# A change to a kernel

A Trainium2 kernel in raw Bass. Each change is traced through the code before it is run; then its result is given, and at the end why.

## The inputs

From the reference program:

~~~python
kernel_name = 'mk_cond_seq_d4_seqx_r4_fd4b12'
~~~

The reference program's inputs, by name, type and shape:

~~~text
x: float32 [8, 512, 256]
cond_256: float32 [8, 64]
L0_cond_attn_gamma_w: float32 [256, 64]
L0_cond_attn_beta_w: float32 [256, 64]
L0_cond_W_q: float32 [256, 256]
L0_cond_W_k: float32 [256, 256]
L0_cond_W_v: float32 [256, 256]
L0_cond_W_o: float32 [256, 256]
L0_cond_attn_alpha_w: float32 [256, 64]
L0_cond_ffn_gamma_w: float32 [256, 64]
L0_cond_ffn_beta_w: float32 [256, 64]
L0_cond_gate_w: float32 [1024, 256]
L0_cond_hidden_w: float32 [1024, 256]
L0_cond_out_w: float32 [256, 1024]
L0_cond_out_b: float32 [256]
L0_cond_ffn_alpha_w: float32 [256, 64]
L1_cond_norm_w: float32 [256, 64]
L1_cond_up_w: float32 [2048, 256]
L1_cond_down_w: float32 [256, 1024]
L2_cond_Wd: float32 [128, 256]
L2_cond_bd: float32 [128]
L2_cond_Wu: float32 [256, 128]
L2_cond_bu: float32 [256]
L2_cond_Wdd: float32 [32768, 64]
L2_cond_bdd: float32 [32768]
L2_cond_Wdu: float32 [32768, 64]
L2_cond_bdu: float32 [32768]
L3_cond_weight: float32 [256]
L3_cond_bias: float32 [256]
L3_cond_lin_w: float32 [256, 64]
L3_cond_lin_b: float32 [256]
~~~

## The kernel

This version passes the check below. Parts that the changes do not touch are left out, as marked.

~~~python
from contextlib import ExitStack
import numpy as np
import concourse.bass as bass
from concourse import mybir
F32 = mybir.dt.float32
F32R = mybir.dt.float32r
BF16 = mybir.dt.bfloat16
ALU = mybir.AluOpType
ACT = mybir.ActivationFunctionType
AX = mybir.AxisListType
P = 128
B, T, D = 8, 512, 256
HEADS, HD = 16, 16
NC = 64
FF = 1024
BN = 128
TT = T // P
KC = D // P
FC = FF // P
G = 4
NG = HEADS // G
STACKED = ((0, 0, 1, 1, 0, 2), (0, 1, 0, 1, 2, 0))
STACK = len(STACKED[0]) * HD
LEAD = 8
SOFTMAX_SCALE = 0.25
RMS_EPS, LN_EPS = 1e-6, 1e-5
DELTA_SCALE = 0.1
ROUND = 1.5 * 2.0 ** 23
HYPER = 2 * BN * D // 2
SLICE = HYPER // B
HN = 256
AG, AB, FG, FB, L1S = range(5)
NV = 5
R_ALPHA_A, R_ALPHA_F, R_ALPHA_F_B, R_L3 = range(4)
NR = 4
END = object()
class Mark:
    def __init__(self, counter, section, at):
        self.counter, self.section, self.at = counter, section, at
class Counter:
    def __init__(self, prog, sem, step):
        self.prog, self.sem, self.step, self.n, self.pre = prog, sem, step, 0, 0
    def mark(self):
        self.n += self.step
        return Mark(self, self.prog.section, self.n)
class Slot:
    def __init__(self, prog, name):
        self.name, self.free = name, []
        prog.slots.append(self)
class Section:
    def __init__(self, trips):
        self.trips, self.items, self.start, self.total, self.left = trips, {}, {}, {}, {}
class Engine:
    def __init__(self, prog, name, sem):
        self.prog, self.name = prog, name
        self.counter = Counter(prog, sem, 1)
        self.carrier = prog.carrier if name in ("pool", "sp") else None
    def __call__(self, fn, after=(), mark=None, carried=False):
        item = [fn, list(after), None, carried]
        self.prog.section.items.setdefault(self.name, []).append(item)
        self.last = item
        if mark is not None:
            item[2] = mark
            return mark.mark()
        return None
    def mark(self):
        if self.last[2] is None:
            self.last[2] = self.counter
            return self.counter.mark()
        return Mark(self.last[2], self.prog.section, self.last[2].n)
    def wait(self, *marks):
        self.prog.section.items.setdefault(self.name, []).append([None, list(marks), None, True])
    def play(self, e):
        for c in [self.counter] + [c for c in self.prog.counters if c.step != 1 and self.name == "sp"]:
            if c.pre:
                e.sem_inc(c.sem, c.pre)
        for section in self.prog.sections:
            items = section.items.get(self.name, [])
            if section.trips:
                for c, n in section.start.items():
                    if n:
                        e.wait_ge(c.sem, c.pre + n)
                if items:
                    with e.Fori(0, section.trips) as i:
                        self.play_items(e, items, section, i)
            else:
                self.play_items(e, items, section, None)
    def play_items(self, e, items, section, i):
        seen = {}
        for fn, marks, raised, carried in items:
            need = {}
            for m, back in [(m, 0) for m in marks if isinstance(m, Mark)] + [
# ... lines 93 to 103 left out
            for c, at in need.items():
                if at <= seen.get(c, -(10 ** 9)):
                    continue
                seen[c] = at
                e.wait_ge(c.sem, i * section.total[c] + (c.pre + at) if section.trips else c.pre + at)
                if section.trips and (self.carrier is not None or carried):
                    e.sem_inc(self.prog.carrier, 1)
# ... lines 111 to 114 left out
class Program:
    def __init__(self, nc, ctx):
        self.nc, self.ctx = nc, ctx
        self.slots, self.counters = [], []
        self.carrier = ctx.enter_context(nc.semaphore("carrier"))
        self.sections = [Section(0)]
        self.section = self.sections[0]
    def sem(self, name):
        return self.ctx.enter_context(self.nc.semaphore(name))
    def engine(self, name):
        e = Engine(self, name, self.sem(f"done_{name}"))
        self.counters.append(e.counter)
        return e
    def dma_counter(self, name):
        c = Counter(self, self.sem(f"dma_{name}"), 16)
        self.counters.append(c)
        return c
    def slot(self, name):
        return Slot(self, name)
    def loop(self, trips):
        s = Section(trips)
        s.start = {c: c.n for c in self.counters}
        self.sections.append(s)
        self.section = s
        for slot in self.slots:
            slot.free = [slot.name]
    def end_loop(self):
        s = self.section
        for c in self.counters:
            s.total[c] = c.n - s.start[c]
            c.n = s.start[c] + s.trips * s.total[c]
            c.pre = max(c.pre, s.total[c])
        for slot in self.slots:
            s.left[slot.name] = [m for m in slot.free if isinstance(m, Mark)]
        self.sections.append(Section(0))
        self.section = self.sections[-1]
        for slot in self.slots:
            slot.free = s.left[slot.name]
def weave(*flows):
    live = [[f[0], f[1], f[2] if len(f) > 2 else 10 ** 6] for f in flows]
    while live:
        for f in list(live):
            for _ in range(f[1]):
                if next(f[0], END) is END:
                    f[2] = 0
                    break
            f[2] -= 1
            if f[2] <= 0:
                live.remove(f)
def take(flow, n):
    for _ in range(n):
        next(flow, None)
def run(flow):
    for _ in flow:
        pass
def cond_seq(nc, x, cond_t, vec_t, row_t, wqk_t, wv_t, wo_t, wg_t, wh_t, wout_t, out_b, wup_t, wdown_t,
             hyper, wd_t, bdd_t, wu_t, bdu_t, bd, bu, lin_b, ln_w, ln_b, out):
    with ExitStack() as ctx:
        prog = Program(nc, ctx)
        pe, act, dve, pool, sp = (prog.engine(n) for n in ("pe", "act", "dve", "pool", "sp"))
        def dram(name, shape, dt):
            return nc.dram_tensor(name, shape, dt, kind="Internal").ap()
        qk_dram = dram("qk_parts", (2, 3, D, T), BF16)
        rows_dram = dram("rows", (B, NR * D), F32)
        hyper_dram = dram("hyper_out", (2 * B, HYPER), F32)
        mid_dram = dram("mid", (B, P, TT, D), F32)
        def sb(name, shape, dt=F32, on=ctx):
            return on.enter_context(nc.sbuf_tensor(name, shape, dt))
        psum = ctx.enter_context(nc.psum_tensor("psum", [P, 8, 512], F32))
        bank = [prog.slot(f"bank{k}") for k in range(8)]
        def mm(out_, lhs, rhs, start, stop, after=(), **kw):
            pe(lambda e, i: e.matmul(out_, lhs, rhs, start=start, stop=stop, **kw), after)
        def transpose(out_, in_, ident_, after=()):
            pe(lambda e, i: e.transpose(out_, in_, ident_), after)
        def activation(out_, in_, func, after=(), **kw):
            act(lambda e, i: e.activation(out_, in_, func, **kw), after)
            return act.mark()
        def copy(eng, out_, in_, after=()):
            if eng is act:
                return activation(out_, in_, ACT.Copy, after)
            eng(lambda e, i: e.tensor_copy(out_, in_), after)
            return eng.mark()
        def tt(eng, out_, a, b, op, after=()):
            eng(lambda e, i: e.tensor_tensor(out_, a, b, op), after)
            return eng.mark()
        def ts(eng, out_, a, s1, s2, op0, op1, after=()):
            eng(lambda e, i: e.tensor_scalar(out_, a, s1, s2, op0, op1), after)
            return eng.mark()
        def dma(counter, dst, src, after=()):
            def start(e, i):
                return e.dma_start(dst(i) if callable(dst) else dst, src(i) if callable(src) else src)
            return sp(start, after, mark=counter)
        def f32(ap):
            return ap.bitcast(F32)
        def fp32_terms(high, low, w_high, w_low):
            return ((high, w_high), (high, w_low), (low, w_high))
# ... lines 211 to 213 left out
        mhalf = sb("mhalf", [P, TT])
# ... lines 215 to 237 left out
        QS = sb("QS", [P, HEADS, T], BF16, big)
        KS = sb("KS", [P, HEADS, T], BF16, big)
        Hh = sb("Hh", [P, KC, T], F32R, big)
        Hl = sb("Hl", [P, KC, T], F32R, big)
        H = sb("H", [P, KC * T], F32, big)
        XN = H[:, :].rearrange("p (t d) -> p t d", t=TT)
        XA = sb("XA", [P, TT, D], F32, big)
        X1 = sb("X1", [P, TT, D], F32, big)
        VA = sb("VA", [P, TT, HEADS, 2 * HD], F32, big)
        MR = sb("MR", [3 * G, T], BF16, big)
        NM = sb("NM", [P, NG, TT, G], F32, big)
# ... lines 249 to 254 left out
        HW = sb("HW", [P, G * HN], F32, big)
        HO = sb("HO", [P, HN], F32, big)
        def split_pair(name, chunks, n):
            high = sb(name + "_high", [P, chunks, n], F32R, big)
            with ExitStack() as s:
                whole = sb(name + "_whole", [P, chunks, n], F32, s)
            return high, sb(name + "_low", [P, chunks, n], F32R, big), whole
# ... lines 262 to 268 left out
        WDN = sb("WDN", [P, FC, D], BF16, big)
        base = nc.sbuf_base
        with ExitStack() as s:
            PR = sb("PR", [P, 2, G, T], F32, s)
        with ExitStack() as s:
            Gh = sb("Gh", [P, KC, T], F32R, s)
            Gl = sb("Gl", [P, KC, T], F32R, s)
            QT = sb("QT", [P, 2, 3, T], BF16, s)
            QR = sb("QR", [P, T], F32, s)
        with ExitStack() as s:
            ROWV = sb("ROWV", [P, 4 * D], F32, s)
        with ExitStack() as s:
            HV = sb("HV", [P, 2, FF], F32, s)
            Q16 = sb("Q16", [P, 2, FF], BF16, s)
            QT16 = sb("QT16", [P, 2, FC, P], BF16, s)
        sb("hold_first", [P, 2 * G * T], F32, big)
        with ExitStack() as s:
            OA = sb("OA", [P, 2, T], F32, s)
            ON = sb("ON", [P, TT, D], F32, s)
            OTh = sb("OTh", [P, KC, T], F32R, s)
            OTl = sb("OTl", [P, KC, T], F32R, s)
        with ExitStack() as s:
            TAB = sb("TAB", [P, (NV + 3) * D], F32, s)
            DW = sb("DW", [P, FC * D], F32, s)
        with ExitStack() as s:
            SG = sb("SG", [P, 2, T], F32, s)
            PP = sb("PP", [P, 2, T], F32, s)
# ... lines 296 to 298 left out
        slot = {n: prog.slot(n) for n in
                ("QS", "KS", "H0", "H1", "Hparts", "Gparts", "QR", "XA", "X1", "VA", "MR", "NMp", "ss0", "ss1", "rms0", "rms1", "rec", "vec", "bc",
                 "HW", "HO", "QT0", "QT1", "PR0", "PR1", "HV0", "HV1", "Q160", "Q161", "QT160", "QT161",
                 "OA0", "OA1", "ON", "OT", "SG0", "SG1", "PP0", "PP1", "PX0", "PX1", "quant0", "quant1",
                 "qk_dram0", "qk_dram1")}
# ... lines 304 to 313 left out
        slot["XA_ready"] = dma(c_x, XA[:, :, :], x[0].rearrange("(t p) d -> p t d", p=P))
        def load_weights(name, whole, src, queue=sp):
            src = src.rearrange("(c p) n -> p c n", p=P)
            return queue(lambda e, i: e.dma_start(whole, src), mark=c_w[name])
        arrived = {"qk": load_weights("qk", WQK[:, :, :], wqk_t), "v": load_weights("v", WV[:, :, :], wv_t)}
        for n, v in enumerate((lin_b, ln_w, ln_b, out_b)):
            rowv_in = dma(c_rowv, ROWV[0:B, n * D:(n + 1) * D], v.partition_broadcast(B))
        def split_weights(name, high, low, whole, there, eng=dve):
            h2, l2, w2 = (w[:, :, :].rearrange("p c n -> p (c n)") for w in (high, low, whole))
            m_high = copy(act, h2, w2, [there])
            return tt(eng, l2, w2, f32(h2), ALU.subtract, [m_high])
# ... lines 325 to 343 left out
        bank[0].free = [m_v]
        slot["HO"].free = [m_tab, hyper_ready]
        def norm(th, src, src_ready, gamma, beta, banks, to="H"):
# ... lines 347 to 397 left out
        def load_vec(index, after):
            dve(lambda e, i: e.tensor_copy(vec[:, :], vecs[:, :, bass.ds(index(i), 1)].rearrange("p v o -> p (v o)")),
                after)
            return dve.mark()
        def next_batch(i):
            return 0 if i is None else (i + 1) % B
        def load_next():
            slot["XA_ready"] = dma(c_x, XA[:, :, :], lambda i: x[bass.ds(next_batch(i), 1)].rearrange("o (t p) d -> p (o t) d", p=P)
                        if i is not None else x[0].rearrange("(t p) d -> p t d", p=P), slot["XA"].free)
        def norm_next():
            mv = load_vec(next_batch, slot["vec"].free)
            act.wait(mv)
            halves = [norm(th, XA, [[slot["XA_ready"]]] * TT, AG, AB, (2 * th, 2 * th + 1)) for th in range(2)]
            for turn in range(5):
                for n in halves:
                    next(n)
                if turn == 1:
                    slot["XA"].free = [dve.mark()]
                yield
            slot["H_next"] = slot["H_tile"][TT - 1]
            slot["vec"].free = slot["vec_read"]
# ... lines 419 to 477 left out
        RING = (4, 5, 6)
        ring_at = [0]
        def ring():
            k = RING[ring_at[0] % len(RING)]
            ring_at[0] += 1
            return k
        def maxima(h, t, k, tiles=2):
            free = [m for b in range(tiles) for m in bank[k + b].free]
            for b in range(tiles):
                mm(psum[:, k + b, :], QS[0:STACK, h, (t + b) * P:(t + b + 1) * P], KS[0:STACK, h, :], True, True,
                   ([f"stacks{h // 8}"] if started[0] else slot[f"stacks{h // 8}"]) + free)
            m = pe.mark()
            out_ = NM[:, h // G, t:t + tiles, h % G]
            dve(lambda e, i: e.tensor_reduce(out_, psum[:, k:k + tiles, :], AX.X, ALU.max, negate=True), [m])
            r = dve.mark()
            for b in range(tiles):
                bank[k + b].free = [r]
            slot["nm"] = r
        def maxima_parts(g):
            m = copy(dve, NMp[:, :, 0, :], NM[:, g, :, :], [slot["nm"]] + slot["NMp"].free)
            yield
            m = tt(dve, NMr[:, :, :], NM[:, g, :, :], NMp[:, :, 0, :], ALU.subtract, [m])
            yield
            m = copy(dve, NMp[:, :, 1, :], NMr[:, :, :], [m])
            yield
            slot["parts"] = tt(dve, NMp[:, :, 2, :], NMr[:, :, :], NMp[:, :, 1, :], ALU.subtract, [m])
            yield
# ... lines 505 to 535 left out
        def attention():
            started[0] = True
            slot["mrow"] = {g: [f"mrow{g}"] for g in range(LEAD // G)}
            def products(g, kc, pr, ready):
                for j in range(G):
                    mm(psum[32 * j:32 * j + 32, 7, :], VA[:, kc, G * g + j, :], PR[:, pr, j, :], kc == 0, kc == TT - 1,
                       ready + (bank[7].free if kc == 0 else []) + ["V_ready"], tile_position=(0, 32 * j))
                m = pe.mark()
                slot[f"PR{pr}"].free = [m]
                return m
            def group_out(g, m):
                b = g % 2
                m = copy(act if g < 2 else dve, OA[:, b, :], psum[:, 7, :], [m] + slot[f"OA{b}"].free)
                bank[7].free = [m]
                return m
# ... lines 551 to 565 left out
            def scores(h, kc, pr, j):
                k = ring()
                mm(psum[:, k, :], KS[0:STACK + 3, h, kc * P:(kc + 1) * P], QS[0:STACK + 3, h, :], True, True,
                   [f"stacks{h // 8}"] + slot["mrow"][h // G] + bank[k].free)
                m = pe.mark()
                m = activation(PR[:, pr, j, :], psum[:, k, :], ACT.Exp, [m] + slot[f"PR{pr}"].free, scale=SOFTMAX_SCALE)
                bank[k].free = [m]
                return m
# ... lines 574 to 606 left out
            yield
        def attn_out(tb, ob):
            for c in range(KC):
                for t in range(TT):
# ... lines 611 to 644 left out
        def swiglu():
# ... lines 646 to 659 left out
            for f in range(FC):
                b = f % 2
                gb, hb = 2 * b, 2 * b + 1
                cols = slice(f * P, (f + 1) * P)
                marks = []
                pair = (((WGh, WGl), gb), ((WHh, WHl), hb))
                for n in range(2 if f == 0 else 1):
                    tok = slice(n * T // 2, (n + 1) * T // 2) if f == 0 else slice(0, T)
                    high, low = ([m[n], m[1]][f > 0] for m in (slot["H_high"], slot["H_tile"][1:3]))
                    for (wh, wl), bk in pair:
                        for kc in range(KC):
                            for w in (wh, wl):
                                mm(psum[:, bk, tok], w[:, kc, cols], Gh[:, kc, tok], kc == 0 and w is wh, False,
                                   high + bank[bk].free)
                    if f:
                        yield
                    for (wh, wl), bk in pair:
                        for kc in range(KC):
                            mm(psum[:, bk, tok], wh[:, kc, cols], Gl[:, kc, tok], False, kc == KC - 1, low)
                        marks.append(pe.mark())
                    if f == 0 and n == 0:
# ... lines 681 to 683 left out
                bank[gb].free = [m]
                m = tt(dve, PP[:, b, :], SG[:, b, :], psum[:, hb, :], ALU.mult, [m, marks[1]] + slot[f"PP{b}"].free)
                bank[hb].free = [m]
                slot[f"SG{b}"].free = [m]
                mh = activation(PPh[:, b, :], PP[:, b, :], ACT.Copy, [m] + slot[f"PX{b}"].free)
                yield
                ml = tt(dve, PPl[:, b, :], PP[:, b, :], f32(PPh[:, b, :]), ALU.subtract, [mh])
                slot[f"PP{b}"].free = [ml]
                if pend is not None:
# ... lines 693 to 698 left out
            for th in range(2):
                m = slot["halves"][th]
                al = bc[:, R_ALPHA_F:R_ALPHA_F + 1, :].broadcast_to([P, 2, D])
                dst = PP[:, th, :].rearrange("p (t d) -> p t d", t=2)
                m2 = tt(dve, dst, psum[:, 4 + th, :].rearrange("p (t d) -> p t d", t=2), al, ALU.mult,
                        [m] + slot[f"PP{th}"].free)
                bank[4 + th].free = [m2]
                x1 = X1[:, 2 * th:2 * th + 2, :]
                m2 = tt(dve, x1, x1, dst, ALU.add, [m2] + slot["X1_ready"])
                slot[f"PP{th}"].free = [m2]
                slot["X1_tile"][2 * th] = slot["X1_tile"][2 * th + 1] = [m2]
                yield
            slot["bc"].free = [m2]
        def geglu():
            pend = None
            def down(t, b, ready_):
                tb = psum[:, 4, :].bitcast(BF16)
                for f in range(FC):
                    transpose(tb[:, f * P:(f + 1) * P], Q16[:, b, f * P:(f + 1) * P], ident16[:, :],
                              ready_ + bank[4].free)
                m = pe.mark()
                slot[f"Q16{b}"].free = [m]
                m = copy(act, QT16[:, b, :, :].rearrange("p f t -> p (f t)"), tb, [m] + slot[f"QT16{b}"].free)
                bank[4].free = [m]
                return m
            def finish(t, b, ready_):
                for f in range(FC):
                    mm(psum[:, 5, 0:D], QT16[:, b, f, :], WDN[:, f, :], f == 0, f == FC - 1, ready_ + bank[5].free)
                m = pe.mark()
                slot[f"QT16{b}"].free = [m]
                dve(lambda e, i: e.scalar_tensor_tensor(out=X1[:, t, :], in0=psum[:, 5, 0:D], scalar=quant[:, b, 2:3],
                                                        in1=X1[:, t, :], op0=ALU.mult, op1=ALU.add), [m])
                m = dve.mark()
                bank[5].free = [m]
                slot[f"quant{b}"].free = [m]
                return m
            pair = 0
            last = older = None
            for t in range(TT):
                b = t % 2
                for hf in range(2):
                    gb, vb = 2 * (pair % 2), 2 * (pair % 2) + 1
                    pair += 1
                    marks = []
                    tok = slice(t * P, (t + 1) * P)
                    both = [(bk, slice(off + hf * 512, off + hf * 512 + 512)) for bk, off in ((gb, FF), (vb, 0))]
                    for bk, cols in both:
                        for kc in range(KC):
                            for w in (WUPh, WUPl):
                                mm(psum[:, bk, :], Hh[:, kc, tok], w[:, kc, cols], kc == 0 and w is WUPh, False,
                                   slot["H_high"][t // 2] + bank[bk].free)
                    for bk, cols in both:
                        for kc in range(KC):
                            mm(psum[:, bk, :], Hl[:, kc, tok], WUPh[:, kc, cols], False, kc == KC - 1, slot["H_tile"][t])
                        marks.append(pe.mark())
                    hv = HV[:, b, hf * 512:(hf + 1) * 512]
                    m = activation(hv, psum[:, gb, :], ACT.Gelu, [marks[0]] + slot[f"HV{b}"].free)
                    bank[gb].free = [m]
                    m = tt(dve, hv, hv, psum[:, vb, :], ALU.mult, [m, marks[1]])
                    bank[vb].free = [m]
                    dve(lambda e, i, b=b, hf=hf, hv=hv: e.tensor_reduce(
                        quant[:, b, 4 + hf:5 + hf], hv, AX.X, ALU.max, apply_absolute_value=True),
                        [m] + slot[f"quant{b}"].free)
                    if t == TT - 1 and hf == 1:
                        activation(spare[:, :], zero[:, :], ACT.Exp)
                    if hf == 0 and older is not None:
                        finish(*older)
                    if hf == 1 and last is not None:
                        older = (*last[0:2], [down(*last)])
                    yield
                hv = HV[:, b, :]
                m = tt(dve, quant[:, b, 0:1], quant[:, b, 4:5], quant[:, b, 5:6], ALU.max, [dve.mark()])
                m = ts(dve, quant[:, b, 1:2], quant[:, b, 0:1], 1e-5, 1.0 / 127.0, ALU.max, ALU.mult, [m])
                ts(dve, quant[:, b, 2:3], quant[:, b, 1:2], down_mean[:, :], None, ALU.mult, ALU.bypass, [m])
                dve(lambda e, i, b=b: e.reciprocal(quant[:, b, 3:4], quant[:, b, 1:2]))
                m = dve.mark()
                m2 = []
                free = slot[f"Q16{b}"].free + slot["QT_out"]
                cut = FF // 2 if t == TT - 1 else FF
                if cut < FF:
                    md = ts(dve, hv[:, cut:], hv[:, cut:], quant[:, b, 3:4], ROUND, ALU.mult, ALU.add, [m])
                    m2 = [ts(dve, Q16[:, b, cut:], hv[:, cut:], ROUND, None, ALU.subtract, ALU.bypass,
                             [md] + free)]
                m = activation(hv[:, 0:cut], hv[:, 0:cut], ACT.Identity, [m], scale=quant[:, b, 3:4], bias=rounds[:, 0:1])
                m = activation(Q16[:, b, 0:cut], hv[:, 0:cut], ACT.Identity, [m] + free,
                               scale=1.0, bias=rounds[:, 1:2])
                slot[f"HV{b}"].free = [m] + m2
                last = (t, b, [m] + m2)
            slot["Hparts"].free = [marks[1]]
            finish(*older)
            yield
            m = down(*last)
            yield
            m = finish(last[0], last[1], [m])
            there = dma(c_mid, lambda i: mid_dram[bass.ds(i, 1)].rearrange("o p t d -> (o p) t d"), X1[:, :, :], [m])
            slot["X1"].free = [there]
            yield
        def hyper_load(q):
            slot["HW_ready"] = [dma(c_hw, HW[:, :], lambda i: hyper[:, bass.ds(i * SLICE + q * G * HN, G * HN)],
                                    slot["HW"].free)]
        def hyper_slice(banks):
            quarters = SLICE // (G * HN)
            for q in range(quarters):
                bk = banks[q]
                for j in range(G):
                    mm(psum[32 * j:32 * j + 32, bk, 0:HN], hyper_lhs[:, :], HW[:, j * HN:(j + 1) * HN], True, True,
                       slot["HW_ready"] + bank[bk].free, tile_position=(0, 32 * j))
                m = pe.mark()
                slot["HW"].free = [m]
                if q + 1 < quarters:
                    hyper_load(q + 1)
                m = copy(act, HO[:, :], psum[:, bk, 0:HN], [m] + slot["HO"].free)
                bank[bk].free = [m]
                for j in range(G):
                    dma(c_ho, lambda i, q=q, j=j: hyper_dram[:, bass.ds(i * SLICE + (q * G + j) * HN, HN)],
                        HO[32 * j:32 * j + 2 * B, :], [m])
                slot["HO"].free = [Mark(c_ho, prog.section, c_ho.n)]
                yield
        slot["H_tile"] = [[] for _ in range(TT)]
# ... lines 818 to 820 left out
        for name, whole, src in (("o", WO[:, :, :], wo_t), ("gate", WG[:, :, :], wg_t), ("hidden", WH[:, :, :], wh_t),
                                 ("out", WOUT[:, :, :], wout_t), ("up", WUP[:, :, :], wup_t),
                                 ("down", DW[:, :].rearrange("p (c n) -> p c n", c=FC), wdown_t)):
            arrived[name] = load_weights(name, whole, src, pool)
        pe.wait(split_weights("qk", WQKh, WQKl, WQK, arrived["qk"]))
        pe.wait(split_weights("v", WVh, WVl, WV, arrived["v"]))
        run(qk_next(0, (2, 3)))
        run(qk_next(1, (2, 3)))
        run(v_next((4, 5)))
        rowv = ROWV[0:B, :]
        rows = X1[0:B, :, :].rearrange("p t d -> p (t d)")
        copy(dve, rows[:, 0:2 * D], psum[0:B, 6, 0:2 * D], [m_tab, rowv_in])
        tt(dve, rows[:, 2 * D:3 * D], psum[0:B, 6, D:2 * D], rowv[:, 3 * D:4 * D], ALU.mult)
        m_rows = tt(dve, rows[:, 3 * D:4 * D], psum[0:B, 7, 0:D], rowv[:, 0:D], ALU.add)
        bank[6].free = bank[7].free = [m_rows]
# ... lines 836 to 840 left out
        slot["X1"].free = [rows_there]
        sp.wait(rows_there)
        lead = maxima_lead(tuple(range(8)))
        pe.wait(ones_there, va_init)
        act.wait(m_rows)
        for name, high, low, whole in (("o", WOh, WOl, WO), ("gate", WGh, WGl, WG), ("hidden", WHh, WHl, WH),
                                       ("out", WOUTh, WOUTl, WOUT), ("up", WUPh, WUPl, WUP)):
            pe.wait(split_weights(name, high, low, whole, arrived[name], dve if name == "o" else pool))
            take(lead, 4)
        dve(lambda e, i: e.tensor_reduce(quant[:, 0, 0:1], DW[:, :], AX.X, ALU.add, apply_absolute_value=True),
# ... lines 851 to 855 left out
        bank[3].free = [m]
# ... lines 857 to 860 left out
        signs_ready = ts(dve, WDN[:, :, :].rearrange("p c n -> p (c n)"), DW[:, :], -1.0, None, ALU.max, ALU.bypass, [m])
        pe.wait(signs_ready)
        run(lead)
        prog.loop(B)
# ... lines 865 to 887 left out
        run(qk0)
        mv = load_vec(lambda i: i, slot["vec"].free)
        act.wait(mv)
        na, nb = (norm(th, X1, slot["X1_tile"], FG, FB, (2 * th, 2 * th + 1), "G") for th in range(2))
        take(fin, 1)
# ... lines 893 to 905 left out
        run(nv)
        m = tt(pool, X1[:, :, :], X1[:, :, :], bc[:, R_ALPHA_F_B:R_ALPHA_F_B + 1, :].broadcast_to([P, TT, D]), ALU.add,
               slot["rms1"].free)
        slot["X1_ready"] = [m]
        take(ffn, 5)
        weave((ffn, 1, 4 * FC - 8), (lead, 1, 4 * FC - 8))
        activation(spare[:, :], zero[:, :], ACT.Gelu)
        na, nb = (norm(th, X1, slot["X1_tile"], L1S, None, (2 * th, 2 * th + 1)) for th in range(2))
# ... lines 914 to 928 left out
        run(qk1)
        weave((l1, 1, 7), (lead, 1, 7))
        take(l1, 1)
        take(hyp, 1)
        take(lead, 3)
        take(l1, 1)
        run(lead)
        run(l1)
        slot["vec"].free = slot["vec_read"]
        for name in ("stacks0", "stacks1", "V_ready"):
            prog.section.left[name] = slot[name]
        for g in range(LEAD // G):
            prog.section.left[f"mrow{g}"] = slot["mrow"][g]
        prog.end_loop()
        big.close()
        x3 = [sb(f"x3_{k}", [P, TT, D]) for k in range(2)]
        xth = [sb(f"xth{k}", [P, KC, T], F32R) for k in range(2)]
        xtl = [sb(f"xtl{k}", [P, KC, T], F32R) for k in range(2)]
        raw = [sb(f"raw{k}", [P, 2, D]) for k in range(2)]
        wb = [sb(f"wb{k}", [P, 2, D]) for k in range(2)]
        wbh = [sb(f"wbh{k}", [P, 2, D], F32R) for k in range(2)]
        wbl = [sb(f"wbl{k}", [P, 2, D], F32R) for k in range(2)]
        dn = [sb(f"dn{k}", [P, T]) for k in range(2)]
        dnh = [sb(f"dnh{k}", [P, T], F32R) for k in range(2)]
        dnl = [sb(f"dnl{k}", [P, T], F32R) for k in range(2)]
        y = [sb(f"y{k}", [P, TT, D]) for k in range(2)]
        l3row = [sb(f"l3row{k}", [P, D]) for k in range(2)]
        stats = [sb(f"stats{k}", [P, TT, 6]) for k in range(2)]
        mv2 = [sb(f"mv{k}", [P, TT, 2]) for k in range(2)]
        rstd = [sb(f"rstd{k}", [P, 2, TT]) for k in range(2)]
        wbase = sb("wbase", [P, 2, D])
        wbias = sb("wbias", [P, 2, D])
        bd_col = sb("bd_col", [P, 1])
        bu_bc = sb("bu_bc", [P, D])
        w2_bc = sb("w2_bc", [P, D])
        c_in2 = prog.dma_counter("in2")
        c_x3 = [prog.dma_counter(f"x3_{k}") for k in range(2)]
        c_y = [prog.dma_counter(f"y_{k}") for k in range(2)]
        names2 = [f"{n}{k}" for n in ("x3", "xt", "raw", "wb", "wbp", "dn", "dnp", "y", "l3", "st") for k in range(2)]
        s2 = {n: prog.slot("t_" + n) for n in names2}
        everything = [Mark(c, prog.sections[0], c.n) for c in prog.counters if c.n]
        for e in (pe, act, dve, pool, sp):
            e.wait(*everything)
        dma(c_in2, wbase[:, 0, :].rearrange("p (c n) -> p c n", c=KC), wd_t.rearrange("(c p) n -> p c n", p=P))
        dma(c_in2, wbase[:, 1, :], wu_t)
        dma(c_in2, wbias[:, 0, :].rearrange("p (c n) -> p c n", c=KC), bdd_t.rearrange("(c p) n -> p c n", p=P))
        dma(c_in2, wbias[:, 1, :], bdu_t)
        dma(c_in2, bd_col[:, :], bd.rearrange("(p o) -> p o", o=1))
        dma(c_in2, bu_bc[:, :], bu.partition_broadcast(P))
        m = dma(c_in2, w2_bc[:, :], ln_w.partition_broadcast(P))
        dve(lambda e, i: e.scalar_tensor_tensor(out=wbase[:, :, :], in0=wbias[:, :, :], scalar=DELTA_SCALE,
                                                in1=wbase[:, :, :], op0=ALU.mult, op1=ALU.add), [m])
        tt(dve, w2_bc[:, :], w2_bc[:, :], w2_bc[:, :], ALU.mult, [m])
        dve.mark()
        prog.loop(B // 2)
        def l2l3(k):
            def at(i):
                return 2 * i + k
            b0 = 4 * k
            xk = x3[k]
            n = c_x3[k]
            free = s2[f"x3{k}"].free + s2[f"raw{k}"].free + s2[f"l3{k}"].free
            dma(n, xk[:, :, :], lambda i: mid_dram[bass.ds(at(i), 1)].rearrange("o p t d -> (o p) t d"), free)
            for kc in range(KC):
                dma(n, raw[k][:, 0, kc * BN:(kc + 1) * BN],
                    lambda i, kc=kc: hyper_dram[bass.ds(at(i) + kc * B, 1), 0:HYPER // 2]
                    .rearrange("o (p n) -> (o p) n", p=P))
                dma(n, raw[k][64 * kc:64 * kc + 64, 1, :],
                    lambda i, kc=kc: hyper_dram[bass.ds(at(i) + kc * B, 1), HYPER // 2:HYPER]
                    .rearrange("o (p n) -> (o p) n", p=64))
            there = dma(n, l3row[k][:, :], lambda i: rows_dram[bass.ds(at(i), 1), 3 * D:4 * D].broadcast_to([P, D]))
            yield
            dve(lambda e, i: e.scalar_tensor_tensor(out=wb[k][:, :, :], in0=raw[k][:, :, :], scalar=DELTA_SCALE,
                                                    in1=wbase[:, :, :], op0=ALU.mult, op1=ALU.add),
                [there] + s2[f"wb{k}"].free)
            m = dve.mark()
            s2[f"raw{k}"].free = [m]
            mh = activation(wbh[k][:, :, :], wb[k][:, :, :], ACT.Copy, [m] + s2[f"wbp{k}"].free)
            w_ready = tt(dve, wbl[k][:, :, :], wb[k][:, :, :], f32(wbh[k][:, :, :]), ALU.subtract, [mh])
            s2[f"wb{k}"].free = [w_ready]
            for c in range(KC):
                bk = b0 + c
                for t in range(TT):
                    transpose(psum[:, bk, t * P:(t + 1) * P], xk[:, t, c * P:(c + 1) * P], ident[:, :],
                              [there] + bank[bk].free)
                m = pe.mark()
                mh = activation(xth[k][:, c, :], psum[:, bk, :], ACT.Copy, [m] + s2[f"xt{k}"].free)
                x_ready = tt(dve, xtl[k][:, c, :], psum[:, bk, :], f32(xth[k][:, c, :]), ALU.subtract, [mh])
                bank[bk].free = [x_ready]
            mp = tt(pool, xk[:, :, :], xk[:, :, :], bu_bc[:, :].unsqueeze(1).broadcast_to([P, TT, D]), ALU.add,
                    [m, there])
            yield
            bk = b0 + 2
            q = 0
            for kc in range(KC):
                cols = slice(kc * BN, (kc + 1) * BN)
                for w, h in ((wbh, xth), (wbh, xtl), (wbl, xth)):
                    mm(psum[:, bk, :], w[k][:, 0, cols], h[k][:, kc, :], q == 0, q == 5,
                       [w_ready, x_ready] + bank[bk].free)
                    q += 1
            m = pe.mark()
            s2[f"xt{k}"].free = [m]
            yield
            m = activation(dn[k][:, :], psum[:, bk, :], ACT.Relu, [m] + s2[f"dn{k}"].free, bias=bd_col[:, :])
            bank[bk].free = [m]
            mh = activation(dnh[k][:, :], dn[k][:, :], ACT.Copy, [m] + s2[f"dnp{k}"].free)
            ml = tt(dve, dnl[k][:, :], dn[k][:, :], f32(dnh[k][:, :]), ALU.subtract, [mh])
            s2[f"dn{k}"].free = [ml]
            for th in range(2):
                bk = b0 + th
                for t2 in range(2):
                    t = 2 * th + t2
                    q = 0
                    for h, w in ((dnh, wbh), (dnh, wbl), (dnl, wbh)):
                        mm(psum[:, bk, t2 * D:(t2 + 1) * D], h[k][:, t * P:(t + 1) * P], w[k][:, 1, :], q == 0, q == 2,
                           [ml] + bank[bk].free)
                        q += 1
                m = pe.mark()
                xt2 = xk[:, 2 * th:2 * th + 2, :]
                m2 = tt(dve, xt2, psum[:, bk, :].rearrange("p (t d) -> p t d", t=2), xt2, ALU.add, [m, mp])
                bank[bk].free = [m2]
            s2[f"dnp{k}"].free = [m]
            s2[f"wbp{k}"].free = [m]
            yield
            for t in range(TT):
                dve(lambda e, i, t=t: e.bn_stats(stats[k][:, t, :], xk[:, t, :]), [m2])
            m = dve.mark()
            for t in range(TT):
                dve(lambda e, i, t=t: e.bn_aggr(mv2[k][:, t, :], stats[k][:, t, :]), [m] + s2[f"st{k}"].free, carried=True)
            m_s = dve.mark()
            m = ts(pool, rstd[k][:, 0, :], mv2[k][:, :, 1], 1.0, LN_EPS, ALU.mult, ALU.add, [m_s] + s2[f"st{k}"].free)
            m = tt(pool, rstd[k][:, 1, :], rstd[k][:, 0, :], mhalf[:, :], ALU.pow, [m])
            for t in range(TT):
                ts(dve, y[k][:, t, :], xk[:, t, :], mv2[k][:, t, 0:1], rstd[k][:, 1, t:t + 1], ALU.subtract, ALU.mult,
                   [m] + s2[f"y{k}"].free)
            m = dve.mark()
            s2[f"x3{k}"].free = [m]
            s2[f"st{k}"].free = [m]
            yield
            m = tt(dve, y[k][:, :, :], y[k][:, :, :], w2_bc[:, :].unsqueeze(1).broadcast_to([P, TT, D]), ALU.mult, [m])
            m = tt(pool, y[k][:, :, :], y[k][:, :, :], l3row[k][:, :].unsqueeze(1).broadcast_to([P, TT, D]), ALU.add, [m])
            s2[f"l3{k}"].free = [m]
            m = dma(c_y[k], lambda i: out[bass.ds(at(i), 1)].rearrange("o (t p) d -> p (o t) d", p=P), y[k][:, :, :], [m])
            s2[f"y{k}"].free = [m]
            yield
        weave((l2l3(0), 1), (l2l3(1), 1))
        prog.end_loop()
        sp.wait(*[Mark(c, prog.sections[0], c.n) for c in c_y])
        block = ctx.enter_context(nc.Block())
        block.sync(sp.play)
        block.gpsimd(pool.play)
        block.scalar(act.play)
        block.vector(dve.play)
        block.tensor(pe.play)
def kernel(x, cond_256, L0_cond_attn_gamma_w, L0_cond_attn_beta_w, L0_cond_W_q, L0_cond_W_k, L0_cond_W_v, L0_cond_W_o,
           L0_cond_attn_alpha_w, L0_cond_ffn_gamma_w, L0_cond_ffn_beta_w, L0_cond_gate_w, L0_cond_hidden_w, L0_cond_out_w,
           L0_cond_out_b, L0_cond_ffn_alpha_w, L1_cond_norm_w, L1_cond_up_w, L1_cond_down_w, L2_cond_Wd, L2_cond_bd,
           L2_cond_Wu, L2_cond_bu, L2_cond_Wdd, L2_cond_bdd, L2_cond_Wdu, L2_cond_bdu, L3_cond_weight, L3_cond_bias,
           L3_cond_lin_w, L3_cond_lin_b):
    import concourse.bacc as bacc
    from concourse.bass_utils import run_bass_kernel_spmd
    def a(v):
        return np.asarray(v)
    def tr(*ws):
        return np.concatenate([a(w) for w in ws], axis=0).T
    wdd = a(L2_cond_Wdd).reshape(BN, D, NC).transpose(2, 1, 0).reshape(NC, 2, -1)
    wdu = a(L2_cond_Wdu).reshape(D, BN, NC).transpose(2, 1, 0).reshape(NC, 2, -1)
    hyper = np.concatenate([wdd, wdu], axis=2).transpose(1, 0, 2).reshape(2 * NC, -1)
    arrays = {
# ... lines 1098 to 1111 left out
        "wd_t": tr(L2_cond_Wd),
        "bdd_t": a(L2_cond_bdd).reshape(BN, D).T,
        "wu_t": tr(L2_cond_Wu),
        "bdu_t": a(L2_cond_bdu).reshape(D, BN).T,
        "bd": a(L2_cond_bd),
        "bu": a(L2_cond_bu),
# ... lines 1118 to 1123 left out
    for name, v in arrays.items():
        v = np.ascontiguousarray(v)
        ins["in_" + name] = v
        args.append(nc.dram_tensor("in_" + name, v.shape, mybir.dt.from_np(v.dtype), kind="ExternalInput").ap())
    out = nc.dram_tensor("out", (B, T, D), F32, kind="ExternalOutput").ap()
# ... lines 1129 to 1131 left out
~~~

## The check

Each version is built for the chip and then run in the instruction-level simulator with its race detector on. The run must end, and the outputs must be finite and agree with the reference within bounds. A version can fail by a data race, a semaphore race, a deadlock, NaN or inf, wrong values, a read of memory that it has not written, or a refusal by the build. The simulator fills memory that was never written with NaN and refuses most reads of bytes that still belong to an earlier tile.

## Change 1, to the kernel above

~~~diff
--- before.py
+++ after.py
@@ -29,6 +29,8 @@
 HYPER = 2 * BN * D // 2
 SLICE = HYPER // B
 HN = 256
+STAGGER = 2
+UNROLL = 4
 AG, AB, FG, FB, L1S = range(5)
 NV = 5
 R_ALPHA_A, R_ALPHA_F, R_ALPHA_F_B, R_L3 = range(4)
@@ -718,7 +720,7 @@
                               ready_ + bank[4].free)
                 m = pe.mark()
                 slot[f"Q16{b}"].free = [m]
-                m = copy(act, QT16[:, b, :, :].rearrange("p f t -> p (f t)"), tb, [m] + slot[f"QT16{b}"].free)
+                m = copy(act, QT16[:, b, :, :].rearrange("p f t -> p (f t)"), tb, [m] + slot[f"QT16{b}"].free + slot["QT_out"])
                 bank[4].free = [m]
                 return m
             def finish(t, b, ready_):
@@ -773,7 +775,7 @@
                 dve(lambda e, i, b=b: e.reciprocal(quant[:, b, 3:4], quant[:, b, 1:2]))
                 m = dve.mark()
                 m2 = []
-                free = slot[f"Q16{b}"].free + slot["QT_out"]
+                free = slot[f"Q16{b}"].free + slot["QT_out"][0:1 + b]
                 cut = FF // 2 if t == TT - 1 else FF
                 if cut < FF:
                     md = ts(dve, hv[:, cut:], hv[:, cut:], quant[:, b, 3:4], ROUND, ALU.mult, ALU.add, [m])
@@ -941,34 +943,52 @@
             prog.section.left[f"mrow{g}"] = slot["mrow"][g]
         prog.end_loop()
         big.close()
-        x3 = [sb(f"x3_{k}", [P, TT, D]) for k in range(2)]
-        xth = [sb(f"xth{k}", [P, KC, T], F32R) for k in range(2)]
-        xtl = [sb(f"xtl{k}", [P, KC, T], F32R) for k in range(2)]
-        raw = [sb(f"raw{k}", [P, 2, D]) for k in range(2)]
-        wb = [sb(f"wb{k}", [P, 2, D]) for k in range(2)]
-        wbh = [sb(f"wbh{k}", [P, 2, D], F32R) for k in range(2)]
-        wbl = [sb(f"wbl{k}", [P, 2, D], F32R) for k in range(2)]
-        dn = [sb(f"dn{k}", [P, T]) for k in range(2)]
-        dnh = [sb(f"dnh{k}", [P, T], F32R) for k in range(2)]
-        dnl = [sb(f"dnl{k}", [P, T], F32R) for k in range(2)]
-        y = [sb(f"y{k}", [P, TT, D]) for k in range(2)]
-        l3row = [sb(f"l3row{k}", [P, D]) for k in range(2)]
-        stats = [sb(f"stats{k}", [P, TT, 6]) for k in range(2)]
-        mv2 = [sb(f"mv{k}", [P, TT, 2]) for k in range(2)]
-        rstd = [sb(f"rstd{k}", [P, 2, TT]) for k in range(2)]
+        def two(name, shape, dt=F32):
+            return [sb(f"{name}{k}", shape, dt) for k in range(2)]
+        x3 = two("x3_", [P, TT, D])
+        xr = two("xr", [P, TT, D])
+        xth, xtl = two("xth", [P, KC, T], F32R), two("xtl", [P, KC, T], F32R)
+        raw = two("raw", [P, 2, D])
+        wb = two("wb", [P, 2, D])
+        wbh, wbl = two("wbh", [P, 2, D], F32R), two("wbl", [P, 2, D], F32R)
+        dn = two("dn", [P, T])
+        dnh, dnl = two("dnh", [P, T], F32R), two("dnl", [P, T], F32R)
+        y = two("y", [P, TT, D])
+        l3row = two("l3row", [P, D])
+        stats = two("stats", [P, TT, 6])
+        mv2 = two("mv", [P, TT, 2])
+        rstd = two("rstd", [P, 2, TT])
         wbase = sb("wbase", [P, 2, D])
         wbias = sb("wbias", [P, 2, D])
         bd_col = sb("bd_col", [P, 1])
         bu_bc = sb("bu_bc", [P, D])
         w2_bc = sb("w2_bc", [P, D])
         c_in2 = prog.dma_counter("in2")
-        c_x3 = [prog.dma_counter(f"x3_{k}") for k in range(2)]
-        c_y = [prog.dma_counter(f"y_{k}") for k in range(2)]
-        names2 = [f"{n}{k}" for n in ("x3", "xt", "raw", "wb", "wbp", "dn", "dnp", "y", "l3", "st") for k in range(2)]
-        s2 = {n: prog.slot("t_" + n) for n in names2}
+        c_x3, c_raw, c_l3, c_y = ([prog.dma_counter(f"{n}_{k}") for k in range(2)] for n in ("x3", "raw", "l3", "y"))
+        s2 = {f"{n}{k}": prog.slot(f"t_{n}{k}")
+              for n in ("x3", "xr", "xt", "raw", "wb", "wbp", "dn", "dnp", "y", "l3", "st") for k in range(2)}
+        def load_batch(k, at):
+            there = {}
+            there["x3"] = dma(c_x3[k], x3[k][:, :, :],
+                              lambda i: mid_dram[bass.ds(at(i), 1)].rearrange("o p t d -> (o p) t d"), s2[f"x3{k}"].free)
+            for kc in range(KC):
+                dma(c_raw[k], raw[k][:, 0, kc * BN:(kc + 1) * BN],
+                    lambda i, kc=kc: hyper_dram[bass.ds(at(i) + kc * B, 1), 0:HYPER // 2]
+                    .rearrange("o (p n) -> (o p) n", p=P), s2[f"raw{k}"].free)
+                there["raw"] = dma(c_raw[k], raw[k][64 * kc:64 * kc + 64, 1, :],
+                                   lambda i, kc=kc: hyper_dram[bass.ds(at(i) + kc * B, 1), HYPER // 2:HYPER]
+                                   .rearrange("o (p n) -> (o p) n", p=64))
+            slot[f"loaded{k}"] = there
+        def load_row(k, at):
+            there = slot[f"loaded{k}"]
+            there["l3"] = dma(c_l3[k], l3row[k][:, :],
+                              lambda i: rows_dram[bass.ds(at(i), 1), 3 * D:4 * D].broadcast_to([P, D]), s2[f"l3{k}"].free)
         everything = [Mark(c, prog.sections[0], c.n) for c in prog.counters if c.n]
         for e in (pe, act, dve, pool, sp):
             e.wait(*everything)
+        for k in range(2):
+            load_batch(k, lambda i, k=k: k)
+            load_row(k, lambda i, k=k: k)
         dma(c_in2, wbase[:, 0, :].rearrange("p (c n) -> p c n", c=KC), wd_t.rearrange("(c p) n -> p c n", p=P))
         dma(c_in2, wbase[:, 1, :], wu_t)
         dma(c_in2, wbias[:, 0, :].rearrange("p (c n) -> p c n", c=KC), bdd_t.rearrange("(c p) n -> p c n", p=P))
@@ -980,62 +1000,56 @@
                                                 in1=wbase[:, :, :], op0=ALU.mult, op1=ALU.add), [m])
         tt(dve, w2_bc[:, :], w2_bc[:, :], w2_bc[:, :], ALU.mult, [m])
         dve.mark()
-        prog.loop(B // 2)
-        def l2l3(k):
-            def at(i):
-                return 2 * i + k
+        prog.loop(B // UNROLL)
+        for k in range(2):
+            slot[f"loaded{k}"] = {n: f"{n}_loaded{k}" for n in ("x3", "raw", "l3")}
+        def l2l3(n):
+            k = n % 2
             b0 = 4 * k
-            xk = x3[k]
-            n = c_x3[k]
-            free = s2[f"x3{k}"].free + s2[f"raw{k}"].free + s2[f"l3{k}"].free
-            dma(n, xk[:, :, :], lambda i: mid_dram[bass.ds(at(i), 1)].rearrange("o p t d -> (o p) t d"), free)
-            for kc in range(KC):
-                dma(n, raw[k][:, 0, kc * BN:(kc + 1) * BN],
-                    lambda i, kc=kc: hyper_dram[bass.ds(at(i) + kc * B, 1), 0:HYPER // 2]
-                    .rearrange("o (p n) -> (o p) n", p=P))
-                dma(n, raw[k][64 * kc:64 * kc + 64, 1, :],
-                    lambda i, kc=kc: hyper_dram[bass.ds(at(i) + kc * B, 1), HYPER // 2:HYPER]
-                    .rearrange("o (p n) -> (o p) n", p=64))
-            there = dma(n, l3row[k][:, :], lambda i: rows_dram[bass.ds(at(i), 1), 3 * D:4 * D].broadcast_to([P, D]))
-            yield
+            xk, xo = x3[k], xr[k]
+            loaded = slot[f"loaded{k}"]
             dve(lambda e, i: e.scalar_tensor_tensor(out=wb[k][:, :, :], in0=raw[k][:, :, :], scalar=DELTA_SCALE,
                                                     in1=wbase[:, :, :], op0=ALU.mult, op1=ALU.add),
-                [there] + s2[f"wb{k}"].free)
+                [loaded["raw"]] + s2[f"wb{k}"].free)
             m = dve.mark()
             s2[f"raw{k}"].free = [m]
             mh = activation(wbh[k][:, :, :], wb[k][:, :, :], ACT.Copy, [m] + s2[f"wbp{k}"].free)
-            w_ready = tt(dve, wbl[k][:, :, :], wb[k][:, :, :], f32(wbh[k][:, :, :]), ALU.subtract, [mh])
-            s2[f"wb{k}"].free = [w_ready]
+            mp = tt(pool, xo[:, :, :], xk[:, :, :], bu_bc[:, :].unsqueeze(1).broadcast_to([P, TT, D]), ALU.add,
+                    [loaded["x3"]] + s2[f"xr{k}"].free)
+            x_read = []
             for c in range(KC):
                 bk = b0 + c
                 for t in range(TT):
                     transpose(psum[:, bk, t * P:(t + 1) * P], xk[:, t, c * P:(c + 1) * P], ident[:, :],
-                              [there] + bank[bk].free)
+                              [loaded["x3"]] + bank[bk].free)
                 m = pe.mark()
-                mh = activation(xth[k][:, c, :], psum[:, bk, :], ACT.Copy, [m] + s2[f"xt{k}"].free)
-                x_ready = tt(dve, xtl[k][:, c, :], psum[:, bk, :], f32(xth[k][:, c, :]), ALU.subtract, [mh])
+                mx = activation(xth[k][:, c, :], psum[:, bk, :], ACT.Copy, [m] + s2[f"xt{k}"].free)
+                if c == 0:
+                    w_ready = tt(dve, wbl[k][:, :, :], wb[k][:, :, :], f32(wbh[k][:, :, :]), ALU.subtract, [mh])
+                    s2[f"wb{k}"].free = [w_ready]
+                x_ready = tt(dve, xtl[k][:, c, :], psum[:, bk, :], f32(xth[k][:, c, :]), ALU.subtract, [mx])
                 bank[bk].free = [x_ready]
-            mp = tt(pool, xk[:, :, :], xk[:, :, :], bu_bc[:, :].unsqueeze(1).broadcast_to([P, TT, D]), ALU.add,
-                    [m, there])
+            s2[f"x3{k}"].free = [m, mp]
             yield
             bk = b0 + 2
             q = 0
-            for kc in range(KC):
-                cols = slice(kc * BN, (kc + 1) * BN)
-                for w, h in ((wbh, xth), (wbh, xtl), (wbl, xth)):
-                    mm(psum[:, bk, :], w[k][:, 0, cols], h[k][:, kc, :], q == 0, q == 5,
+            for w, h in ((wbh, xth), (wbh, xtl), (wbl, xth)):
+                for kc in range(KC):
+                    mm(psum[:, bk, :], w[k][:, 0, kc * BN:(kc + 1) * BN], h[k][:, kc, :], q == 0, q == 5,
                        [w_ready, x_ready] + bank[bk].free)
                     q += 1
             m = pe.mark()
             s2[f"xt{k}"].free = [m]
-            yield
+            l3_here = loaded["l3"]
+            load_batch(k, lambda i: (UNROLL * i + n + 2) % B)
             m = activation(dn[k][:, :], psum[:, bk, :], ACT.Relu, [m] + s2[f"dn{k}"].free, bias=bd_col[:, :])
             bank[bk].free = [m]
             mh = activation(dnh[k][:, :], dn[k][:, :], ACT.Copy, [m] + s2[f"dnp{k}"].free)
             ml = tt(dve, dnl[k][:, :], dn[k][:, :], f32(dnh[k][:, :]), ALU.subtract, [mh])
             s2[f"dn{k}"].free = [ml]
+            yield
             for th in range(2):
-                bk = b0 + th
+                bk = b0 + (0, 3)[th]
                 for t2 in range(2):
                     t = 2 * th + t2
                     q = 0
@@ -1044,36 +1058,46 @@
                            [ml] + bank[bk].free)
                         q += 1
                 m = pe.mark()
-                xt2 = xk[:, 2 * th:2 * th + 2, :]
+                xt2 = xo[:, 2 * th:2 * th + 2, :]
                 m2 = tt(dve, xt2, psum[:, bk, :].rearrange("p (t d) -> p t d", t=2), xt2, ALU.add, [m, mp])
                 bank[bk].free = [m2]
+                for t in (2 * th, 2 * th + 1):
+                    dve(lambda e, i, t=t: e.bn_stats(stats[k][:, t, :], xo[:, t, :]), [m2])
             s2[f"dnp{k}"].free = [m]
             s2[f"wbp{k}"].free = [m]
-            yield
-            for t in range(TT):
-                dve(lambda e, i, t=t: e.bn_stats(stats[k][:, t, :], xk[:, t, :]), [m2])
             m = dve.mark()
             for t in range(TT):
                 dve(lambda e, i, t=t: e.bn_aggr(mv2[k][:, t, :], stats[k][:, t, :]), [m] + s2[f"st{k}"].free, carried=True)
             m_s = dve.mark()
             m = ts(pool, rstd[k][:, 0, :], mv2[k][:, :, 1], 1.0, LN_EPS, ALU.mult, ALU.add, [m_s] + s2[f"st{k}"].free)
-            m = tt(pool, rstd[k][:, 1, :], rstd[k][:, 0, :], mhalf[:, :], ALU.pow, [m])
+            m_r = tt(pool, rstd[k][:, 1, :], rstd[k][:, 0, :], mhalf[:, :], ALU.pow, [m])
+            yield
             for t in range(TT):
-                ts(dve, y[k][:, t, :], xk[:, t, :], mv2[k][:, t, 0:1], rstd[k][:, 1, t:t + 1], ALU.subtract, ALU.mult,
-                   [m] + s2[f"y{k}"].free)
+                ts(dve, y[k][:, t, :], xo[:, t, :], mv2[k][:, t, 0:1], rstd[k][:, 1, t:t + 1], ALU.subtract, ALU.mult,
+                   [m_r] + s2[f"y{k}"].free)
             m = dve.mark()
-            s2[f"x3{k}"].free = [m]
+            s2[f"xr{k}"].free = [m]
             s2[f"st{k}"].free = [m]
             yield
             m = tt(dve, y[k][:, :, :], y[k][:, :, :], w2_bc[:, :].unsqueeze(1).broadcast_to([P, TT, D]), ALU.mult, [m])
-            m = tt(pool, y[k][:, :, :], y[k][:, :, :], l3row[k][:, :].unsqueeze(1).broadcast_to([P, TT, D]), ALU.add, [m])
+            m = tt(pool, y[k][:, :, :], y[k][:, :, :], l3row[k][:, :].unsqueeze(1).broadcast_to([P, TT, D]), ALU.add,
+                   [m, l3_here])
             s2[f"l3{k}"].free = [m]
-            m = dma(c_y[k], lambda i: out[bass.ds(at(i), 1)].rearrange("o (t p) d -> p (o t) d", p=P), y[k][:, :, :], [m])
+            m = dma(c_y[k], lambda i: out[bass.ds(UNROLL * i + n, 1)].rearrange("o (t p) d -> p (o t) d", p=P),
+                    y[k][:, :, :], [m])
             s2[f"y{k}"].free = [m]
-            yield
-        weave((l2l3(0), 1), (l2l3(1), 1))
+            load_row(k, lambda i: (UNROLL * i + n + 2) % B)
+            yield
+        flows = [l2l3(n) for n in range(UNROLL)]
+        for turn in range(STAGGER * (UNROLL - 1) + 5):
+            for n, flow in enumerate(flows):
+                if turn >= STAGGER * n:
+                    next(flow, None)
+        for k in range(2):
+            for n, m in slot[f"loaded{k}"].items():
+                prog.section.left[f"{n}_loaded{k}"] = [m]
         prog.end_loop()
-        sp.wait(*[Mark(c, prog.sections[0], c.n) for c in c_y])
+        sp.wait(*[Mark(c, prog.sections[0], c.n) for c in c_y + c_x3 + c_raw + c_l3])
         block = ctx.enter_context(nc.Block())
         block.sync(sp.play)
         block.gpsimd(pool.play)
~~~

### Trace

1. Hunks in order.
 - Constants `STAGGER = 2` and `UNROLL = 4`.
 - geglu `down`: the act copy into `QT16[b]` also waits on `slot["QT_out"]`.
 - geglu `free`: the write of `Q16[b]` waits on `QT_out[0:1 + b]` only.
 - Tail allocation: helper `two`, new SBUF pair `xr`, new slot `xr`, counters `c_raw`, `c_l3` beside `c_x3`, `c_y`.
 - `load_batch`/`load_row`, called for batches 0 and 1 before the tail loop.
 - The loop has B//4 = 2 trips with four flows. Flow n uses buffers and banks of k = n % 2, and each flow prefetches batch (4i+n+2) % 8.
 - In `l2l3`: the pool add writes `xr`, the wbl split moves, the down matmuls are reordered, and the up product uses banks b0 and b0+3. bn_stats moves earlier and the yields change.
 - Manual staggering, `left` entries for the prefetched loads, and a longer final `sp.wait`.

2. Overlay bytes from `base`, per partition.
 - Gh is 2·512·4 = 4096 and Gl the same, so they fill 0–8192. QT is 2·3·512·2 = 6144: QT0 8192–11264, QT1 11264–14336. QR is 14336–16384.
 - HV fills 0–8192. Q16[0] is 8192–10240, Q16[1] 10240–12288, QT16[0] 12288–14336, QT16[1] 14336–16384.
 - So of QT0, QT1 and QR, Q16[0] meets only QT0. Q16[1] meets QT0 and QT1, QT16[0] meets QT1, and QT16[1] meets QR.

3. Is the shortened wait enough? b=0 takes `QT_out[0:1]` and b=1 takes `QT_out[0:2]`. With one completion mark per QT buffer, in buffer order, that matches step 2 exactly. QT16[0], once covered only through Q16's wait, now has its own full wait: `+ slot["QT_out"]`. QT16[1] over QR also keeps the full list. The lines that build `QT_out` and those of qk_next are left out, so its order and length cannot be confirmed. Nothing printed contradicts the slice.

4. Preload counters. Before the loop each k issues one x3 DMA (c_x3 = 16), four raw DMAs (c_raw = 64) and one row DMA (c_l3 = 16). sp has passed `e.wait(*everything)`, so DRAM intermediates and the old SBUF users are finished. Each k has two flows in the loop, so per trip the totals are x3 32, raw 128, l3 32.

5. First trip: does `"x3_loaded0"` name the preload? The left mark is flow 2's load, at 16+32 = 48. A reference one trip back takes off the total 32, giving 16, plus `c.pre`. Raw: 64+128−128 = 64. l3: 16+32−32 = 16. All three equal the preload's completion. play_items' lines that resolve names are partly left out, but `slot.free = [slot.name]` uses the same convention. Loop entry also waits for `c.pre + n` on every counter, so the preloads have landed at trip 0 in any case. In trip 1 the wait for x3 is 32+pre+16, which is flow 2's load of trip 0.

6. Which batch arrives? Trip 0: flow 0 reads batch 0 and prefetches 2, flow 1 reads 1 and prefetches 3, flow 2 loads 4, flow 3 loads 5. Trip 1: flow 0 reads batch 4 and loads 6, flow 1 loads 7, flow 2 loads 8%8 = 0, flow 3 loads 1. The outputs `UNROLL * i + n` are 0..7. hyper rows are at most 7+8 = 15 of 16. All are in bounds.

7. Generator timing. Flow 0 runs at turns 0–4, flow 1 at 2–6, flow 2 at 4–8, flow 3 at 6–10. The range is 2·3+5 = 11 turns and each flow has five yields, so every flow reaches its last one. Does flow 2 see `loaded["l3"]`? At turn 4 the enumeration advances flow 0 first, and its `load_row` adds "l3" to the dictionary made at turn 1. Then flow 2 starts and reads `slot["loaded0"]`. At turn 6 flow 1 likewise precedes flow 3. At the end, the dictionaries hold all three keys, from flows 2 and 3.

8. Closures: `n` and `k` are locals of `l2l3` that are never reassigned. `kc=kc`, `t=t` and `k=k` are bound. `load_batch` keeps its own `at`. Parameters replace the old local name `n = c_x3[k]`, which is gone.

9. x3 reuse. PE transposes wait `loaded["x3"]` and pool's add waits it too. Then `s2[f"x3{k}"].free = [m, mp]`, where m is the last pe mark because the activation result is now `mx`. The prefetch waits both. The old in-place hazard of pool writing under the transposes is gone, since pool writes `xo`.

10. xr reuse: the pool write waits `s2[f"xr{k}"].free`, the dve mark after the four normalising reads. DVE's in-place add waits `[m, mp]`. bn_stats reads only the half just written and waits its `m2`, a completion mark, which answers the Trainium skill's VectorE warning that the DRAIN does not make a same-engine read safe. bn_aggr waits the mark of the last bn_stats. The y reads wait `m_r`; that pool mark follows `m_s`, so the mv2 values are complete as well.

11. raw, wb, row. raw is read by one DVE instruction, whose mark frees it for four DMAs. In flight, the four share a counter. The reader waits for the full 64, and the next four start only after that reader. That satisfies the DMA page's warning about partial counts filling a shared semaphore. wbl's write waits `mh`, which waited `wbp` free from PE. It also marks wb free after both readers. `l3_here` is captured before `load_batch`, the pool add waits it, and only then does `load_row` overwrite the row.

12. PSUM, k=0. Transposes use banks 0 and 1, each freed by its `x_ready`, a DVE read behind the act read. Down uses bank 2, freed by Relu. Up uses banks 0 and 3, freed by `m2`. k=1 uses 4, 5, 6, 4, 7. Every first matmul waits `bank[bk].free`, so no two engines share a bank unordered. Do two start flags in one up bank break a sum? The t2=0 group finishes before t2=1 begins, so clearing bits without data does no harm, per the Trainium skill's PSUM page. Reordered down matmuls still have q = 0 as start and q = 5 as stop in one group.

13. Other reuse: xth is guarded by `xt` free, and xtl through `mx` behind it. dn is guarded by `ml`, and dnh/dnl by `dnp`, which takes the pe mark before `m = dve.mark()` replaces it. stats is read by bn_aggr, whose mark pool waits. The same-k DVE y step waits pool before a later flow rewrites stats. y is guarded by c_y's mark.

14. Deadlock: sp blocks on each wait. In a trip its order is batch load 0, batch load 1, output 0, row 0, and onward. Each wait names a mark emitted earlier in the same interleaving or one trip back, so no cycle forms. Trip 0's backward waits sit at or below the start values plus `pre`.

15. Space and operands: xr adds 8 KiB to a tail of roughly 70 KiB after `big.close()`, well below the limit. The pool add reads and writes SBUF only. The last surplus prefetches are covered by the final wait over `c_y + c_x3 + c_raw + c_l3`, at x3 = 16+64 = 80.

16. Weighing: no fault in the printed lines. The tail's riskiest access is the prefetch into x3, closed by `free = [m, mp]`. The one open point is the order of `QT_out`. The byte layout fits the slice, and the added wait on QT16 matches the overlap. The forecast is a pass.

Verdict before the run: it passes the check (chance of passing: 86 in 100).

### Result

The version passed the check.

## Why change 1 passed

A near version failed with a data race:

~~~text
RaceCondition: Single-core race (core 0)
WRITE(QT16) without proper synchronization with prior op READ(QT) that updates dma_qk_out1 to 96, but this WRITE only waited on dma_qk_out1 >= 80. The prior op is SDMA packets on HWDGE queue of SP (qSPDynamicHW) engines 0,1,2,3,4,5,6,7,8,9,10,11,12,13,14,15 (#95 on engine 0).
Prior Instruction I-371 :  SP DMACopy out=[dt.bfloat16@qk_parts_set+458752:[[512, 128], [131072, 3], [1, 512]]] in=[dt.bfloat16@QT_set+1536:[[3072, 128], [512, 3], [1, 512]]] queue=qSPDynamicHW mode=Copy oob_is_err=True cce_op=AluOpType.bypass single_packet=False ant_dge_precooked=True  update:S[dma_qk_out1]+=16
[cut]
~~~

From that version to this one (the hunks that bear on the fault; 6 others are left out):

~~~diff
--- before.py
+++ after.py
@@ -719,5 +721,5 @@
                 m = pe.mark()
                 slot[f"Q16{b}"].free = [m]
-                m = copy(act, QT16[:, b, :, :].rearrange("p f t -> p (f t)"), tb, [m] + slot[f"QT16{b}"].free)
+                m = copy(act, QT16[:, b, :, :].rearrange("p f t -> p (f t)"), tb, [m] + slot[f"QT16{b}"].free + slot["QT_out"])
                 bank[4].free = [m]
                 return m
~~~

The place most likely to break was the overlay at `base`. Per partition, QT[1] covers bytes 11264–14336 and `QT16[:, 0]` covers 12288–14336, so all of QT16[0] lies on QT[1]. The old code delayed QT16[0] indirectly: the `Q16` write waited on all of `slot["QT_out"]`, and the transposes and the act copy in `down` came after it. The change cuts that wait to `slot["QT_out"][0:1 + b]`, which for b=0 leaves out the second mark. The first `down`, for t=0, runs in the t=1, `hf == 1` turn, before t=1's own Q16 write. The line that keeps order is the copy's added `+ slot["QT_out"]`.

The near version had the slice without that addition. Its message names a read of `QT_set+1536`. A QT row has 3072 elements, so this is the start of QT[1]. The WRITE(QT16) waited on `dma_qk_out1 >= 80` where 96 was needed, one DMA completion of 16 short. The message gives no QT16 index; by layout it is QT16[0], since QT16[1] (14336–16384) misses QT. The deciding rule comes from the code's layout and the message: a buffer over QT[1] must wait for the DMA reading it. The Trainium skill's DMA page agrees that only the full increment shows completion.

On a chip. No chip run of this version is shown, and a pass in the simulator leaves that open.

The trace in hindsight. The forecast was right. Step 3, with step 2's byte table, decided it: it found QT16[0] over QT[1] and named the added wait. Recounted: x3 preload 16, 32 per trip, 80 in all without `pre`; raw 64 and 128; 11 turns; `xr` 8 KiB. Step 3 assumed one mark per QT buffer, in buffer order, because the lines building `QT_out` are left out. The message's separate `dma_qk_out1` fits that assumption, and the pass shows no race from the slice. Step 5 relied on partly left-out lines of play_items to resolve names such as `"x3_loaded0"`; the pass supports that reading.

To carry over. When a wait on one overlaid buffer is narrowed, lay out the bytes of every buffer in the overlay and check each later writer that had been ordered only through that wait; here QT16[0] needed its own wait on the DMA reading QT[1].
